# A change to a kernel

A Trainium2 kernel in Tile for eight cores. Each change is traced through the code before it is run; then its result is given, and at the end why.

## The inputs

From the reference program:

~~~python
kernel_name = 'mk_prb_d1_jaxref_r8_cb12b9'
~~~

The reference program's inputs, by name, type and shape, before any split over the cores:

~~~text
L0_attn_x: bfloat16 [2, 1024, 128]
L0_attn_wq: bfloat16 [128, 1024]
L0_attn_wk_down: bfloat16 [128, 64]
L0_attn_wv_down: bfloat16 [128, 64]
L0_attn_wk_up: bfloat16 [32, 128]
L0_attn_wv_up: bfloat16 [32, 128]
L0_attn_wo: bfloat16 [1024, 128]
L0_ffn_Wqkv: bfloat16 [6, 128, 3072]
L0_ffn_q_scale: bfloat16 [6, 64]
L0_ffn_k_scale: bfloat16 [6, 64]
L0_ffn_Wo: bfloat16 [6, 1024, 128]
L0_ffn_ln_g: bfloat16 [6, 128]
L0_ffn_ln_b: bfloat16 [6, 128]
L0_ffn_W1: bfloat16 [6, 128, 682]
L0_ffn_b1: bfloat16 [6, 682]
L0_ffn_W2: bfloat16 [6, 341, 128]
L0_ffn_b2: bfloat16 [6, 128]
~~~

## The kernel

This version passes the check below. Parts that the changes do not touch are left out, as marked.

~~~python
import ml_dtypes
import numpy as np
import concourse.bass as bass
from concourse import mybir
ACT = mybir.ActivationFunctionType
OP = mybir.AluOpType
AXX = mybir.AxisListType.X
F32 = mybir.dt.float32
BF = mybir.dt.bfloat16
I32 = mybir.dt.int32
DEPTH = 6
NEG = -1.0e30
# ... lines 13 to 17 left out
def _rot_consts():
    half = np.arange(0, 64, 2, dtype=np.float64)
    inv = 1.0 / 10000.0 ** (half / 64)
    base = (half + 0.4 * 64) / (1.4 * 64)
    def rot(pos, sgn):
# ... lines 23 to 34 left out
    st = [rot(r, 1) for r in range(32)] + [rot(c, -1) for c in range(32)] + [rot(c - 32, -1) for c in range(32)]
    return _bf(np.stack(st, axis=1))
def _small_consts():
    ident = np.eye(128)
# ... lines 39 to 48 left out
    cat = np.concatenate([ident, ones, cent, blk2, id32, mask], axis=1)
# ... lines 50 to 53 left out
    per = []
    for j in range(4):
        m = np.where(kk[None, :] <= 32 * j + q[:, None], 0.0, NEG)
        per.append(np.concatenate([mask0[j], np.tile(m, (4, 1)), m.T, np.full((128, 2), 0.0 if j == 0 else 1.0)], axis=1))
    return _bf(cat), _bf(np.stack(per, 0))
class Psum:
    __slots__ = ("t", "bank", "left", "cls")
    def __init__(self, cls):
        self.t = None
        self.bank = None
        self.left = 0
        self.cls = cls
class Op:
    __slots__ = ("eng", "fn", "table", "lat", "fill", "succ", "ndep", "ready", "level", "banks", "src", "idx")
class Planner:
    LAT = 185.0
    SWITCH = 1283.0
# ... lines 71 to 76 stand in the diff
        self.readers = {}
        self.banks = banks
        self.warm = warm
    def op(self, eng, fn, r=(), w=(), table=None, lat=0.0, fill=False):
        o = Op()
        o.eng, o.fn, o.table, o.lat, o.fill = eng, fn, table, lat, fill
        o.succ, o.ndep, o.ready, o.banks, o.src = [], 0, 0.0, [], set()
        o.idx = len(self.ops)
        for k in list(r) + list(w):
            p = k[0] if isinstance(k, tuple) else k
            if isinstance(p, Psum) and p not in o.banks:
                o.banks.append(p)
                p.left += 1
        for k in r:
            x = self.writer.get(k)
            if x is not None:
                o.src.add(x)
            self.readers.setdefault(k, []).append(o)
        for k in w:
            x = self.writer.get(k)
            if x is not None:
                o.src.add(x)
            for x in self.readers.get(k, ()):
                if x is not o:
                    o.src.add(x)
            self.writer[k] = o
            self.readers[k] = []
        o.ndep = len(o.src)
        for x in o.src:
            x.succ.append(o)
        self.ops.append(o)
        return o
    def gap(self, a, e, f):
        if e == f:
            return 0.0 if e == "pe" else 125.0
        return self.LAT
    def run(self):
# ... lines 114 to 119 stand in the diff
                free[e] = 0.0
        queue = [o for o in self.ops if o.ndep == 0]
        placed = self.placed = {}
        self.cost = {}
        bank_free = [(0.0, b) for b in self.banks]
        held = {"f": 0, "m": 0}
        table = None
        order = []
        def bank_time(o):
            new = [p for p in o.banks if p.bank is None]
# ... lines 130 to 134 left out
        while queue:
            cands = []
            for o in queue:
# ... lines 138 to 141 left out
                for e, c in o.eng.items():
                    st = max(free[e], bt)
                    for x in o.src:
                        xe, end = placed[x.idx]
                        st = max(st, end + x.lat + self.gap(x, xe, e))
# ... lines 147 to 163 left out
            o, e, st, c = pick
# ... lines 165 to 179 left out
            if o.table is not None and e == "act":
                table = o.table
            o.fn(e)
            for p in o.banks:
                p.left -= 1
                if p.left == 0:
                    bank_free.append((end + self.LAT, p.bank))
# ... lines 187 to 191 left out
        assert all(o.idx in placed for o in self.ops)
def kernel(tc, ins, outs):
    nc = tc.nc
    with nc.allow_low_precision(reason="bf16 operands, fp32 accumulation"):
        _body(tc, nc, ins, outs[0])
def _body(tc, nc, ins, out):
    v, s, g, t, sy = nc.vector, nc.scalar, nc.gpsimd, nc.tensor, nc.sync
# ... lines 199 to 204 stand in the diff
    rot_np = _rot_consts()
    cat_np, per_np = _small_consts()
    rot_d = nc.inline_tensor(rot_np, name="rotc")
    cat_d = nc.inline_tensor(cat_np, name="catc")
    per_d = nc.inline_tensor(per_np, name="perc")
    import contextlib
    with contextlib.ExitStack() as es:
        C = es.enter_context(tc.sbuf_pool(name="c", bufs=1))
        PP = es.enter_context(tc.psum_pool(name="pp", bufs=1))
        banks = [PP.tile([128, 512], F32, name=f"bank{i}") for i in range(8)]
        P_ = Planner(banks[:7], lambda: t.matmul(banks[7][:, 0:128], cat[:, 0:128], cat[:, 0:128], start=True, stop=True, skip_group_check=True))
        op = P_.op
        bufs = {}
        def buf(name, shape, dt=BF):
            if name not in bufs:
                bufs[name] = C.tile(shape, dt, name=name)
            return bufs[name]
        def bank(cls="f"):
            return Psum(cls)
        def mm(o, lhsT, rhs, start=True, stop=True, tp=None):
            t.matmul(o, lhsT, rhs, start=start, stop=stop, tile_position=tp, skip_group_check=True)
        def pe(fn, r, w, cols=0, small=0, **kw):
            op({"pe": cols / 1.9 + 18.0 * small}, lambda e: fn(), r, w, **kw)
        def cp(e, o, i):
            if e == "act":
                s.activation(o, i, ACT.Copy)
            elif e == "dve":
                v.tensor_copy(o, i)
            else:
                g.tensor_copy(o, i)
        def evac(o, i, n, r, w, only=None, **kw):
            eng = {"act": 51 + 0.833 * n, "dve": 65 + 1.04 * n}
            if only:
                eng = {only: eng[only]}
            op(eng, lambda e: cp(e, o(), i()), r, w, **kw)
        def dve(fn, cost, r, w, **kw):
            op({"dve": cost}, lambda e: fn(), r, w, **kw)
        def act(fn, cost, r, w, **kw):
            op({"act": cost}, lambda e: fn(), r, w, **kw)
        def load(o, i, nbytes, w):
            def go(e):
                with nc.allow_non_contiguous_dma(reason="parameter loads"):
                    (sy if e == "sp" else s).dma_start(out=o, in_=i)
            op({"sp": max(60.0, nbytes / 335.0)}, go, (), w, lat=1900.0)
        ntag = [0]
        def rsqrt(dst, src, n, key_src, key_dst, op0, s0, op1, s1, tag, fill=False):
            a = buf("rs_a" + tag, [128, n], F32)
            y = buf("rs_y" + tag, [128, n], F32)
            w = buf("rs_w" + tag, [128, n], F32)
            ka, ky, kw_ = "rs_a" + tag, "rs_y" + tag, "rs_w" + tag
            c = 68 + 1.04 * n
            dve(lambda: v.tensor_scalar(a[:], src(), s0, s1, op0, op1), c, [key_src], [ka])
            dve(lambda: v.tensor_single_scalar(w[:].bitcast(I32), a[:].bitcast(I32), 1, OP.arith_shift_right), c, [ka], [kw_])
            dve(lambda: v.tensor_scalar(y[:].bitcast(I32), w[:].bitcast(I32), -1.0, float(0x5F3759DF), OP.mult, OP.add), c, [kw_], [ky])
            for it in range(2):
                dve(lambda: v.tensor_tensor(w[:], y[:], y[:], OP.mult), c, [ky], [kw_])
                dve(lambda: v.scalar_tensor_tensor(w[:], w[:], -0.5, a[:], OP.mult, OP.mult), c, [ka], [kw_])
                if it == 0:
                    dve(lambda: v.scalar_tensor_tensor(y[:], w[:], 1.5, y[:], OP.add, OP.mult), c, [kw_], [ky])
# ... lines 264 to 278 stand in the diff
        id32 = cat[:, 386:418]
        mask = cat[:, 418:482]
        mask0 = per[:, 0:64]
        cm = per[:, 64:192]
        cmT = per[:, 192:224]
        wqkv = [buf(f"wqkv{i}", [128, 2048]) for i in range(2)]
# ... lines 285 to 289 left out
        w1 = [buf(f"w1{l}", [128, 6, 128]) for l in range(DEPTH)]
        w2 = [buf(f"w2{l}", [128, 3, 128]) for l in range(DEPTH)]
        b1r = [buf(f"b1r{l}", [1, 768]) for l in range(2)]
        rotc = buf("rotc", [128, 96, 128])
# ... lines 294 to 296 left out
        X = buf("X", [128, 256], F32)
        xs = [buf(f"xs{i}", [128, 296]) for i in range(2)]
        xm = [buf(f"xm{i}", [128, 264]) for i in range(2)]
        hx_r = [buf(f"hx_r{i}", [128, 8, 34]) for i in range(2)]
        xm_r = [buf(f"xm_r{i}", [128, 8, 2]) for i in range(2)]
        k2 = buf("k2", [128, 8, 9, 64])
# ... lines 303 to 309 stand in the diff
        g.memset(ones2[:], 1.0)
        g.memset(tiny[:], 0.0)
        g.memset(vaug[:, :, :, 32:33], 1.0)
        for l in range(DEPTH):
            g.memset(w1[l][:, 2, 64:128], 0.0)
            g.memset(w1[l][:, 5, 64:128], 0.0)
            g.memset(w2[l][64:128, 2, :], 0.0)
        def load_qkv(l):
            W_ = wqkv[l % 2]
            for c in range(2):
                load(W_[:, 1024 * c : 1024 * c + 1024], ins["L0_ffn_Wqkv"][l, :, 1024 * c : 1024 * c + 1024], 262144, [("wqkv", l % 2, c)])
        def load_rest(l):
            for half in range(2):
                load(b1r[l % 2][0:1, 384 * half : 384 * half + 341], ins["L0_ffn_b1"][l : l + 1, 341 * half : 341 * half + 341], 9000, [("b1r", l % 2, half)])
                load(w1[l][:, 3 * half : 3 * half + 2, :], ins["L0_ffn_W1"][l, :, 341 * half : 341 * half + 256].rearrange("p (c f) -> p c f", c=2), 66000, [("w1", l, half, 0)])
                load(w1[l][:, 3 * half + 2, 0:85], ins["L0_ffn_W1"][l, :, 341 * half + 256 : 341 * half + 341], 40000, [("w1", l, half, 1)])
            load(w2[l][:, 0:2, :], ins["L0_ffn_W2"][l, 0:256, :].rearrange("(c p) d -> p c d", p=128), 100000, [("w2", l, 0)])
            load(w2[l][0:85, 2, :], ins["L0_ffn_W2"][l, 256:341, :], 40000, [("w2", l, 1)])
        for h in range(2):
            load(qs2[64 * h : 64 * h + 64, 0, :], ins["L0_ffn_q_scale"].rearrange("l d -> d l"), 56000, ["qs2"])
            load(qs2[64 * h : 64 * h + 64, 1, :], ins["L0_ffn_k_scale"].rearrange("l d -> d l"), 56000, ["qs2"])
        load_qkv(0)
        load(wvm[:], ins["L0_ffn_Wqkv"][:, :, bass.ds(pid * 128 + 2048, 128)].rearrange("l p d -> p l d"), 400000, ["wvm"])
        load(wom2[:], ins["L0_ffn_Wo"][:, bass.ds(pid * 128, 128), :].rearrange("l p d -> p l d"), 400000, ["wom2"])
        for c in (2, 1, 0):
            load(rotc[:, 32 * c : 32 * c + 32, :], rot_d[:, 32 * c : 32 * c + 32, :], 1064000, [("rotc", c)])
        load(lnp[:, 0, :], ins["L0_ffn_ln_g"].rearrange("l d -> d l"), 112000, ["lnp"])
        load(lnp[:, 1, :], ins["L0_ffn_ln_b"].rearrange("l d -> d l"), 112000, ["lnp"])
        load(b2s[:], ins["L0_ffn_b2"].rearrange("l d -> d l"), 112000, ["b2s"])
# ... lines 339 to 342 left out
        wom = buf("wom", [128, 8, 128])
        load(wup[:, 0:128], ins["L0_attn_wk_up"][:, :], 15000, ["wup"])
        load(wup[:, 128:256], ins["L0_attn_wv_up"][:, :], 15000, ["wup"])
        load(wqm[:], ins["L0_attn_wq"].rearrange("p (h d) -> p h d", h=8), 262144, ["wqm"])
        load(wdn[:, 0:64], ins["L0_attn_wk_down"][:, :], 30000, ["wdn"])
        load(wdn[:, 64:128], ins["L0_attn_wv_down"][:, :], 30000, ["wdn"])
# ... lines 349 to 385 stand in the diff
            v.tensor_copy(qs8[:, 1, :], qs2[:, 1, :])
        dve(scales, 150, ["qs2"], ["qs8"])
        lnf = buf("lnf", [128, 2, DEPTH], F32)
# ... lines 389 to 395 stand in the diff
                with tc.collective(replica_groups=ALL, shared_outs=[dst], sems=1) as cc:
                    (recv,) = cc.sems
                    cc.remote_dma_broadcast_einops(dst, src_, remote_sem=recv, repeat="R p f -> S p R f")
                    cc.wait_inc(recv, 16, acquire=[dst])
            op({"pool": 2500.0}, go, r, w, lat=lat)
        def qk_phase(l, ti):
            par = l % 2
            W_ = wqkv[par]
            xi = xs[par][:, 32 + 128 * ti : 160 + 128 * ti]
            xk = [("xs", par, 0), ("xs", par, 1)] if ti else [("xs", par, "h"), ("xs", par, 0)]
            pss = bank()
            raw = [buf(f"raw{qk}_{ti}", [128, 8, 128]) for qk in range(2)]
            sq = [buf(f"sq{qk}_{ti}", [128, 8, 128]) for qk in range(2)]
            nrm = [buf(f"nrm{qk}_{ti}", [128, 8, 128]) for qk in range(2)]
            rn = buf(f"rn_{ti}", [128, 32])
            for qk in (1, 0):
                for hb in range(2):
                    pp = bank()
                    sl = slice(4 * hb, 4 * hb + 4)
                    def proj(qk=qk, hb=hb, pp=pp):
                        for p in range(4):
                            c = 1024 * qk + 512 * hb + 128 * p
                            mm(pp.t[:, 128 * p : 128 * p + 128], W_[:, c : c + 128], xi)
                    pe(proj, xk + [("wqkv", par, qk)], [pp], 512)
                    kr, ks = ("raw", qk, hb, ti), ("sq", qk, hb, ti)
                    evac(lambda qk=qk, sl=sl: raw[qk][:, sl], lambda pp=pp: pp.t[:].rearrange("p (a t) -> p a t", a=4), 512, [pp], [kr])
                    def square(e, qk=qk, sl=sl):
                        if e == "act":
                            s.activation(sq[qk][:, sl], raw[qk][:, sl], ACT.Square)
                            return
                        (v if e == "dve" else g).tensor_tensor(sq[qk][:, sl], raw[qk][:, sl], raw[qk][:, sl], OP.mult)
                    op({"dve": 335.0, "pool": 1107.0, "act": 478.0}, square, [kr], [ks])
                    def sums(qk=qk, hb=hb):
                        for p in range(4):
                            h0 = 16 * qk + 8 * hb + 2 * p
                            mm(pss.t[:, h0 : h0 + 2], sq[qk][:, 4 * hb + p, :], blk2)
                    pe(sums, [ks], [pss], 0, 4)
            rsqrt(rn[:], lambda: pss.t[:, 0:32], 32, pss, ("rn", ti), OP.max, 1e-24, OP.bypass, 0.0, f"32_{ti}")
            for qk in (1, 0):
                for hb in range(2):
                    pr = bank()
                    sl = slice(4 * hb, 4 * hb + 4)
                    def bcast(qk=qk, hb=hb, pr=pr):
                        for p in range(4):
                            for e in range(2):
# ... lines 441 to 452 stand in the diff
                if which == 0:
                    r4 = buf(f"rt0_{ti}", [128, 32, 32])[:].rearrange("p (a w) c -> p a w c", w=4)
                elif which == 1:
                    r4 = k2[:, :, 4 * ti : 4 * ti + 4, 32:64]
                else:
                    r4 = k2[:, :, 4 * ti + 1 : 4 * ti + 5, 0:32]
                for ch in range(2):
                    pr = bank()
                    def rot(which=which, sv=sv, ch=ch, pr=pr):
                        for c in range(16):
                            cc = 16 * ch + c
                            mm(pr.t[:, 32 * c : 32 * c + 32].rearrange("p (a w) -> p a w", a=8), rotc[:, 32 * which + cc, :], sv[:, :, :, cc])
                    pe(rot, [("nrm", qk, 0, ti), ("nrm", qk, 1, ti), ("rotc", which)], [pr], 0, 25)
                    evac(lambda r4=r4, ch=ch: r4[:, :, :, 16 * ch : 16 * ch + 16], lambda pr=pr: pr.t[:].rearrange("p (c a w) -> p a w c", c=16, a=8), 512, [pr], [("rt", which, ch, ti)])
        def rts(which, ti):
            return [("rt", which, 0, ti), ("rt", which, 1, ti)]
        def att_phase(l, ti):
            par = l % 2
            qr = buf(f"rt0_{ti}", [128, 32, 32])
            xin = xs[par]
            xk = [("xs", par, 0), ("xs", par, 1)] if ti else [("xs", par, "h"), ("xs", par, 0)]
            xt = buf(f"xt_{ti}", [128, 2, 128])
            pxt = bank()
            def xtr():
                for gq in range(4):
                    hf, i2 = gq % 2, gq // 2
                    cw = 128 * ti + 32 * gq
                    mm(pxt.t[64 * hf : 64 * hf + 64, 128 * i2 : 128 * i2 + 128], xin[:, cw : cw + 64], ident, tp=(0, 64 * hf))
            pe(xtr, xk, [pxt], 512)
            evac(lambda: xt[:], lambda: pxt.t[:, 0:256].rearrange("p (i d) -> p i d", i=2), 256, [pxt], [("xt", ti)])
# ... lines 483 to 485 left out
            for e in range(2):
                er = slice(64 * e, 64 * e + 64)
# ... lines 488 to 531 left out
            for i2 in range(2):
                evac(lambda i2=i2: pts[:, i2], lambda i2=i2: PT[i2].t[:], 512, [PT[i2]], [("pts", i2, ti)])
                for hf in range(2):
                    pz = bank()
                    hs_ = slice(64 * hf, 64 * hf + 64)
                    pe(lambda i2=i2, hf=hf, hs_=hs_, pz=pz: mm(pz.t[:], xt[hs_, i2], pts[hs_, i2], tp=(64 * hf, 0)), [("pts", i2, ti), ("xt", ti)], [pz], 512)
                    evac(lambda w_=2 * i2 + hf: zs[:, w_], lambda pz=pz: pz.t[:], 512, [pz], [("zs", 2 * i2 + hf, ti)])
            py = bank()
            wv_ = wvor[l][:].rearrange("p r (h d) -> p (r h) d", h=2)
            for e in range(2):
                def yproj(e=e):
                    for p in range(8):
                        o = 256 * e + 32 * p
                        mm(py.t[:, 0:128].rearrange("p (w c) -> p w c", c=32), wv_[:, 2 * p + e, :], zs[:, :, o : o + 32], e == 0 and p == 0, e == 1 and p == 7)
                pe(yproj, [("zs", i, ti) for i in range(4)] + [("wvor", l)], [py], 1024)
            c = slice(128 * ti, 128 * ti + 128)
# ... lines 548 to 599 stand in the diff
            evac(lambda l=l: wvT[l % 2][:], lambda pw=pw: pw.t[:, 0:128], 128, [pw], [("wvT", l % 2)])
            for h in range(2):
                pw = bank()
                hh = slice(64 * h, 64 * h + 64)
                pe(lambda l=l, h=h, hh=hh, pw=pw: mm(pw.t[:, 0:128], wvT[l % 2][hh, :], wom2[hh, l, :], tp=(64 * h, 0)), [("wvT", l % 2), "wom2"], [pw], 128)
                evac(lambda l=l, h=h: wvos[:, l, 128 * h : 128 * h + 128], lambda pw=pw: pw.t[:, 0:128], 128, [pw], [("wvos", l, h)])
            exchange(wvor[l][:], wvos[:, l, :], [("wvos", l, 0), ("wvos", l, 1)], [("wvor", l)], lat=1800.0)
        for l in range(DEPTH):
            par = l % 2
# ... lines 609 to 613 left out
            def kpcopy(e, par=par):
                cp(e, kp_s[par][:].rearrange("p (a c) -> p a c", c=32), k2[:, :, 8, 0:32])
            op({"dve": 200.0, "act": 270.0, "pool": 336.0}, kpcopy, rts(2, 1), [("kp_s", par)])
            exchange(kp_r[par][:], kp_s[par][:], [("kp_s", par)], [("kp_r", par)])
            dve(lambda par=par: v.tensor_copy(k2[:, :, 0, 0:32], kp_r[par][:, bass.ds(left, 1), :].rearrange("p o (a c) -> p (o a) c", c=32)), 135, [("kp_r", par)], ["kl"])
            att_phase(l, 1)
            att_phase(l, 0)
            exchange(xm_r[par][:], xm[par][:, 256:258], [("xm", par, 1, 1)], [("xm_r", par)])
            dve(
                lambda par=par: v.tensor_scalar(xm[par][64:128, 0:1], xm_r[par][64:128, bass.ds(left, 1), 0:1].rearrange("p o f -> p (o f)"), flag[64:128], None, OP.mult),
                130,
                [("xm_r", par)],
# ... lines 626 to 642 stand in the diff
            mm(ptr.t[:, 0:32], wup[:, 0:128], ident[0:32, 0:32])
            mm(ptr.t[:, 32:64], wup[:, 128:256], ident[0:32, 0:32])
        pe(upT, ["wup", "cat"], [ptr], 64)
        evac(lambda: wupT[:], lambda: ptr.t[:, 0:64], 64, [ptr], ["wupT"])
        wqT = buf("wqT", [128, 8, 128])
        for hb in range(2):
            pw = bank("m")
            def wqt(hb=hb, pw=pw):
                for h in range(4):
                    mm(pw.t[:, 128 * h : 128 * h + 128], wqm[:, 4 * hb + h, :], ident)
            pe(wqt, ["wqm", "cat"], [pw], 512)
            evac(lambda hb=hb: wqT[:, 4 * hb : 4 * hb + 4, :], lambda pw=pw: pw.t[:].rearrange("p (h d) -> p h d", h=4), 512, [pw], [("wqT", hb)])
        wql = buf("wql", [128, 256])
        pw = bank("m")
        def mkwql(pw=pw):
            for h in range(8):
                mm(pw.t[:, 32 * h : 32 * h + 32], wqT[:, h, :], wupT[:, 0:32])
# ... lines 660 to 662 left out
        for hb in range(2):
# ... lines 664 to 667 left out
        for hb in range(2):
# ... lines 669 to 689 left out
        for blk in range(8):
            for gg in range(2):
# ... lines 692 to 694 left out
                z_ = it % 2
# ... lines 696 to 714 left out
                for ch in range(nch):
# ... lines 716 to 725 left out
                    act(
# ... lines 727 to 729 left out
                        [("pt", z_, ch)],
                        table="exp",
                        fill=True,
                    )
                py = bank("m")
                def pvm(pt=pt, gg=gg, blk=blk, py=py):
                    for kb in range(blk + 1):
                        mm(py.t[:, 0:33], pt[:, kb, :], vaug[:, kb, gg, :], kb == 0, kb == blk)
                pe(pvm, [("pt", z_, c_) for c_ in range(nch)] + ["vaug"], [py], 0, 2 * (blk + 1))
                dve(lambda rd=rd, py=py: v.reciprocal(rd[:], py.t[:, 32:33]), 71, [py], [("rd", z_)])
                dve(lambda yl=yl, py=py, rd=rd: v.tensor_scalar(yl[:], py.t[:, 0:32], rd[:], None, OP.mult), 158, [py, ("rd", z_)], [("yl", z_)])
                pe(lambda yl=yl, py=py: mm(py.t[0:32, 128:256], yl[:], ident), [("yl", z_)], [py], 128)
                evac(lambda gg=gg, blk=blk: ylT[:, gg, blk], lambda py=py: py.t[0:32, 128:256].rearrange("p (h q) -> p h q", q=32), 128, [py] + [("slot", z_, c_) for c_ in range(2)], [("ylT", gg, blk)])
        mine_a = buf("mine_a", [128, 256])
        pa = bank("m")
        def pam():
            for h in range(8):
# ... lines 747 to 784 stand in the diff
            P_.run()
~~~

## The check

Each version is built for the chip and then run in the instruction-level simulator with its race detector on. The run must end, and the outputs must be finite and agree with the reference within bounds. A version can fail by a data race, a semaphore race, a deadlock, NaN or inf, wrong values, a read of memory that it has not written, or a refusal by the build. The simulator fills memory that was never written with NaN and refuses most reads of bytes that still belong to an earlier tile. Tile gives a tile its slot at its first write; tiles of one tag take their slots in the order in which the code first writes them, while other ready work may be reordered; a deadlock over slots is found when the kernel is built. The race detector takes semaphore waits and drains, with what follows from them, as order. Queue order serves between TensorE's matmuls and transposes, except in the row-tile case below; on another engine it does not order a compute instruction's write after an earlier compute instruction's read, whatever the distance. It also counts as data races, when nothing orders them, two engines on one PSUM bank and 32-partition quadrant, reads included; two matmuls from different row tiles of one tiling mode into one bank and quadrant; and two Pool instructions in which different Q7 cores both read or both write the same 16 partitions, the cores being counted from each operand's start partition. A wait on an engine's compute instruction covers its earlier compute instructions. Most reads of SBUF or PSUM bytes last written under another tensor's name are refused, padding included.

## Change 1, to the kernel above

~~~diff
--- before.py
+++ after.py
@@ -71,6 +71,7 @@
     SLACK = 60.0
     KEEP = 0.8
     nwarm = 0
+    noise = None
     def __init__(self, banks, warm):
         self.ops = []
         self.writer = {}
@@ -114,6 +115,9 @@
         for o in reversed(self.ops):
             c = min(o.eng.values()) + o.lat
             o.level = c + max([x.level + self.LAT * (set(x.eng) != set(o.eng) or "pe" not in o.eng) for x in o.succ], default=0.0)
+        if self.noise:
+            for o in self.ops:
+                o.level += self.noise[1].uniform(-1, 1) * self.noise[0]
         free = {}
         for o in self.ops:
             for e in o.eng:
@@ -199,6 +203,9 @@
     pid = sy.partition_id()
     j_sy = pid % 4
     b_sy = pid // 4
+    pida = s.partition_id()
+    j_ac = pida % 4
+    b_ac = pida // 4
     pidv = v.partition_id()
     jv = pidv % 4
     left = (pidv + 7) % 8
@@ -264,15 +271,16 @@
                 else:
                     dve(lambda: v.scalar_tensor_tensor(dst, w[:], 1.5, y[:], OP.add, OP.mult), c, [kw_, ky], [key_dst])
         x = ins["L0_attn_x"]
-        xl = buf("xl", [128, 8, 128])
-        sy.dma_start(out=xl[:], in_=x[bass.ds(b_sy, 1), :, :].rearrange("o (n p) d -> p (o n) d", p=128))
+        xo = buf("xo", [128, 3, 128])
+        sy.dma_start(out=xo[:, 0:2, :], in_=x[bass.ds(b_sy, 1), bass.ds(j_sy * 256, 256), :].rearrange("o (n p) d -> p (o n) d", p=128))
+        s.dma_start(out=xo[:, 2, :], in_=x[bass.ds(b_ac, 1), bass.ds((j_ac * 256 + 896) % 1024, 128), :].rearrange("o p d -> (o p) d"))
         cat = buf("cat", [128, cat_np.shape[1]])
         s.dma_start(out=cat[:], in_=cat_d[:, :])
         per = buf("per", [128, per_np.shape[2]])
         sy.dma_start(out=per[:], in_=per_d[bass.ds(j_sy, 1), :, :].rearrange("o p f -> p (o f)"))
-        op({"sp": 1.0}, lambda e: None, (), ["xl"], lat=4500.0)
+        op({"sp": 1.0}, lambda e: None, (), ["xo"], lat=3500.0)
         op({"sp": 1.0}, lambda e: None, (), ["cat"], lat=3000.0)
-        op({"sp": 1.0}, lambda e: None, (), ["per"], lat=5000.0)
+        op({"sp": 1.0}, lambda e: None, (), ["per"], lat=4000.0)
         ident = cat[:, 0:128]
         ones = cat[:, 128:256]
         blk2 = cat[:, 384:386]
@@ -303,7 +311,7 @@
         kp_s = [buf(f"kp_s{i}", [128, 256]) for i in range(2)]
         kp_r = [buf(f"kp_r{i}", [128, 8, 256]) for i in range(2)]
         vaug = buf("vaug", [128, 8, 2, 33])
-        ones2 = buf("ones2", [1, 128])
+        ones2 = buf("ones2", [1, 256])
         tiny = buf("tiny", [1, 2])
         for a in xs + xm + b1r:
             g.memset(a[:], 0.0)
@@ -349,37 +357,49 @@
         load_qkv(1)
         load(wom[:], ins["L0_attn_wo"].rearrange("(h d) o -> d h o", d=128), 400000, ["wom"])
         load_rest(1)
-        mv = buf("mv", [128, 8, 2], F32)
-        st = buf("st", [128, 8, 6], F32)
-        rst = buf("rst", [128, 8], F32)
-        xnt = buf("xnt", [128, 8, 128])
-        xnT = buf("xnT", [128, 1024])
-        for i in range(8):
-            dve(lambda i=i: v.bn_stats(st[:, i, :], xl[:, i, :]), 202, ["xl"], [("st", i)])
-        for i in range(8):
-            dve(lambda i=i: v.bn_aggr(mv[:, i, :], st[:, i, :]), 75, [("st", i)], ["mv"])
-        rsqrt(rst[:], lambda: mv[:, :, 1], 8, "mv", "rst", OP.mult, 1.0, OP.add, 1e-5, "8")
-        for i in range(8):
-            dve(lambda i=i: v.tensor_scalar(xnt[:, i, :], xl[:, i, :], mv[:, i, 0:1], rst[:, i : i + 1], OP.subtract, OP.mult), 223, ["xl", "mv", "rst"], [("xnt", i)])
-        for hb in range(2):
-            px = bank()
-            for i in range(4):
-                pe(lambda hb=hb, i=i, px=px: mm(px.t[:, 128 * i : 128 * i + 128], xnt[:, 4 * hb + i, :], ident), [("xnt", 4 * hb + i), "cat"], [px], 128)
-            evac(lambda hb=hb: xnT[:, 512 * hb : 512 * hb + 512], lambda px=px: px.t[:], 512, [px], [("xnT", hb)])
-        xnTk = [("xnT", 0), ("xnT", 1)]
+        def rstd_of(dst, var, n, r, w):
+            op({"pool": 100.0 + 160.0 * n}, lambda e: g.tensor_scalar(dst, var, 1e-5, -0.5, OP.add, OP.pow), r, w)
+        def norm_in(src_t, key, n, tag, fill):
+            mv = buf("mv" + tag, [128, n, 2], F32)
+            st = buf("st" + tag, [128, n, 6], F32)
+            rst = buf("rst" + tag, [128, n], F32)
+            xnt = buf("xnt" + tag, [128, n, 128])
+            for i in range(n):
+                dve(lambda i=i: v.bn_stats(st[:, i, :], src_t[:, i, :]), 202, [key], [("st" + tag, i)], fill=fill)
+                dve(lambda i=i: v.bn_aggr(mv[:, i, :], st[:, i, :]), 75, [("st" + tag, i)], ["mv" + tag], fill=fill)
+            rstd_of(rst[:], mv[:, :, 1], n, ["mv" + tag], ["rst" + tag])
+            for i in range(n):
+                dve(lambda i=i: v.tensor_scalar(xnt[:, i, :], src_t[:, i, :], mv[:, i, 0:1], rst[:, i : i + 1], OP.subtract, OP.mult), 223, [key, "mv" + tag, "rst" + tag], [("xnt" + tag, i)], fill=fill)
+            return xnt
         flag = buf("flag", [128, 1], F32)
         dve(lambda: v.tensor_copy(flag[:], per[:, 224:225]), 70, ["per"], ["flag"])
+        xno = norm_in(xo, "xo", 3, "o", False)
+        pxo = [bank(), bank()]
+        for i in range(3):
+            pe(lambda i=i: mm(pxo[i // 2].t[:, 128 * (i % 2) : 128 * (i % 2) + 128], xno[:, i, :], ident), [("xnto", i), "cat"], [pxo[i // 2]], 128)
+        evac(lambda: xs[0][0:64, 32:288], lambda: pxo[0].t[0:64, 0:256], 256, [pxo[0]], [("xs", 0, 0), ("xs", 0, 1)], only="dve")
+        evac(lambda: xs[0][64:128, 33:289], lambda: pxo[0].t[64:128, 0:256], 256, [pxo[0]], [("xsu", 0)], only="act")
+        op({"pe": 1.0}, lambda e: None, [("xsu", 0)], [("xs", 0, 0), ("xs", 0, 1)])
+        evac(lambda: X[:], lambda: pxo[0].t[:, 0:256], 256, [pxo[0]], [("X", 0), ("X", 1)])
+        def halo0():
+            v.tensor_scalar(xs[0][0:64, 0:32], pxo[1].t[0:64, 96:128], flag[0:64], None, OP.mult)
+            v.tensor_scalar(xs[0][64:128, 0:33], pxo[1].t[64:128, 95:128], flag[64:128], None, OP.mult)
+        dve(halo0, 280, [pxo[1], "flag"], [("xs", 0, "h")])
+        xnTk = [("xnT", 0), ("xnT", 1)]
+        def norm_all():
+            xl = buf("xl", [128, 8, 128])
+            def go(e):
+                sy.dma_start(out=xl[:], in_=x[bass.ds(b_sy, 1), :, :].rearrange("o (n p) d -> p (o n) d", p=128))
+            op({"sp": 800.0}, go, (), ["xl"], lat=1900.0)
+            xnt = norm_in(xl, "xl", 8, "a", True)
+            for hb in range(2):
+                px = bank("m")
+                for i in range(4):
+                    pe(lambda hb=hb, i=i, px=px: mm(px.t[:, 128 * i : 128 * i + 128], xnt[:, 4 * hb + i, :], ident), [("xnta", 4 * hb + i), "cat"], [px], 128)
+                evac(lambda hb=hb: xnT[:, 512 * hb : 512 * hb + 512], lambda px=px: px.t[:], 512, [px], [("xnT", hb)])
+            dve(lambda: v.tensor_copy(xq[:], xnT[:].rearrange("p (n k) -> p n k", n=8)[:, :, bass.ds(jv * 32, 32)]), 200, xnTk, ["xq"], fill=True)
+        xnT = buf("xnT", [128, 1024])
         xq = buf("xq", [128, 8, 32])
-        hs = ((jv + 3) % 4) * 256
-        def halo0():
-            v.tensor_scalar(xs[0][0:64, 0:32], xnT[0:64, bass.ds(hs + 224, 32)], flag[0:64], None, OP.mult)
-            v.tensor_scalar(xs[0][64:128, 0:33], xnT[64:128, bass.ds(hs + 223, 33)], flag[64:128], None, OP.mult)
-        def first_xs():
-            v.tensor_copy(xs[0][0:64, 32:288], xnT[0:64, bass.ds(jv * 256, 256)])
-            v.tensor_copy(xs[0][64:128, 33:289], xnT[64:128, bass.ds(jv * 256, 256)])
-        dve(first_xs, 300, xnTk, [("xs", 0, 0), ("xs", 0, 1)])
-        dve(halo0, 200, xnTk + ["flag"], [("xs", 0, "h")])
-        dve(lambda: v.tensor_copy(X[:], xnT[:, bass.ds(jv * 256, 256)]), 250, xnTk, [("X", 0), ("X", 1)])
         qs8 = buf("qs8", [128, 2, DEPTH], F32)
         def scales():
             v.tensor_scalar(qs8[:, 0, :], qs2[:, 0, :], 8.0, None, OP.mult)
@@ -389,7 +409,6 @@
         dve(lambda: v.tensor_copy(lnf[:], lnp[:]), 80, ["lnp"], ["lnf"])
         b2f = buf("b2f", [128, DEPTH], F32)
         dve(lambda: v.tensor_copy(b2f[:], b2s[:]), 75, ["b2s"], ["b2f"])
-        dve(lambda: v.tensor_copy(xq[:], xnT[:].rearrange("p (n k) -> p n k", n=8)[:, :, bass.ds(jv * 32, 32)]), 200, xnTk, ["xq"], fill=True)
         mine = buf("mine", [128, 256])
         def exchange(dst, src_, r, w, lat=900.0):
             def go(e):
@@ -441,12 +460,22 @@
                                 h0 = 16 * qk + 8 * hb + 2 * p + e
                                 mm(pr.t[64 * e : 64 * e + 64, 128 * p : 128 * p + 128], rn[:, h0 : h0 + 1].broadcast_to([128, 64]), ident, tp=(0, 64 * e))
                     pe(bcast, [("rn", ti)], [pr], 512)
-                    dve(
-                        lambda qk=qk, sl=sl, pr=pr: v.scalar_tensor_tensor(nrm[qk][:, sl], raw[qk][:, sl], qs8[:, qk, l : l + 1], pr.t[:].rearrange("p (a t) -> p a t", a=4), OP.mult, OP.mult),
-                        663,
-                        [pr, ("raw", qk, hb, ti), "qs8"],
-                        [("nrm", qk, hb, ti)],
-                    )
+                    kn = ("nrm", qk, hb, ti)
+                    if hb == 0:
+                        dve(
+                            lambda qk=qk, sl=sl, pr=pr: v.scalar_tensor_tensor(nrm[qk][:, sl], raw[qk][:, sl], qs8[:, qk, l : l + 1], pr.t[:].rearrange("p (a t) -> p a t", a=4), OP.mult, OP.mult),
+                            663,
+                            [pr, ("raw", qk, hb, ti), "qs8"],
+                            [kn],
+                        )
+                    else:
+                        act(
+                            lambda qk=qk, sl=sl, pr=pr: s.activation(nrm[qk][:, sl], pr.t[:].rearrange("p (a t) -> p a t", a=4), ACT.Copy, scale=qs8[:, qk, l : l + 1]),
+                            571,
+                            [pr, "qs8"],
+                            [kn],
+                        )
+                        dve(lambda qk=qk, sl=sl: v.tensor_tensor(nrm[qk][:, sl], nrm[qk][:, sl], raw[qk][:, sl], OP.mult), 335, [("raw", qk, hb, ti)], [kn])
             for which in (2, 1, 0):
                 qk = 1 if which else 0
                 sv = nrm[qk][:].rearrange("p a (w c) -> p a w c", c=32)
@@ -548,52 +577,72 @@
             dve(lambda: v.tensor_tensor(X[:, c], X[:, c], py.t[:, 0:128], OP.add), 202, [py], [("X", ti)])
             evac(lambda: xm[par][0:64, 128 * ti : 128 * ti + 128], lambda: X[0:64, c], 128, [("X", ti)], [("xm", par, ti, 0)], only="dve")
             evac(lambda: xm[par][64:128, 128 * ti + 1 : 128 * ti + 129], lambda: X[64:128, c], 128, [("X", ti)], [("xm", par, ti, 1)], only="act")
-        def ffn_phase(l, ti):
+        def ffn_phase(l):
             par = l % 2
             xmid = xm[par]
-            c = slice(128 * ti, 128 * ti + 128)
-            xk = [("xm", par, ti, 0), ("xm", par, ti, 1), ("xm", par, "h") if ti == 0 else ("xm", par, 0, 1)]
-            T_ = f"_{ti}"
             pc = bank()
-            pe(lambda: mm(pc.t[:, 0:128], xmid[:, c], ident), xk, [pc], 128)
-            st_ = buf("fst" + T_, [128, 6], F32)
-            mv_ = buf("fmv" + T_, [128, 2], F32)
-            rstd = buf("frs" + T_, [128, 1], F32)
-            xc = buf("fxc" + T_, [128, 128])
-            xn = buf("fxn" + T_, [128, 128])
-            dve(lambda: v.bn_stats(st_[:], pc.t[:, 0:128]), 202, [pc], ["fst" + T_])
-            dve(lambda: v.bn_aggr(mv_[:], st_[:]), 75, ["fst" + T_], ["fmv" + T_])
-            rsqrt(rstd[:], lambda: mv_[:, 1:2], 1, "fmv" + T_, "frs" + T_, OP.mult, 1.0, OP.add, 1e-5, "1" + T_)
-            dve(lambda: v.tensor_scalar(xc[:], pc.t[:, 0:128], mv_[:, 0:1], rstd[:], OP.subtract, OP.mult), 202, [pc, "fmv" + T_, "frs" + T_], ["fxc" + T_])
+            mv_ = buf("fmv", [128, 2, 2], F32)
+            rstd = buf("frs", [128, 2], F32)
+            xc = buf("fxc", [128, 256])
+            xn = buf("fxn", [128, 256])
+            for ti in (1, 0):
+                st_ = buf(f"fst{ti}", [128, 6], F32)
+                c = slice(128 * ti, 128 * ti + 128)
+                xk = [("xm", par, ti, 0), ("xm", par, ti, 1), ("xm", par, "h") if ti == 0 else ("xm", par, 0, 1)]
+                pe(lambda c=c: mm(pc.t[:, c], xmid[:, c], ident), xk, [pc], 128)
+            for ti in (1, 0):
+                st_ = buf(f"fst{ti}", [128, 6], F32)
+                c = slice(128 * ti, 128 * ti + 128)
+                dve(lambda st_=st_, c=c: v.bn_stats(st_[:], pc.t[:, c]), 202, [pc], [("fst", ti)])
+                dve(lambda st_=st_, ti=ti: v.bn_aggr(mv_[:, ti, :], st_[:]), 75, [("fst", ti)], [("fmv", ti)])
+            rstd_of(rstd[:], mv_[:, :, 1], 2, [("fmv", 0), ("fmv", 1)], ["frs"])
             pn = bank()
-            pe(lambda: mm(pn.t[:, 0:128], xc[:], ident), ["fxc" + T_], [pn, "pnk" + T_], 128)
-            dve(lambda: v.tensor_scalar(xn[:], pn.t[:, 0:128], lnf[:, 0, l : l + 1], lnf[:, 1, l : l + 1], OP.mult, OP.add), 202, [pn, "lnf"], ["fxn" + T_])
-            gl = buf("gl" + T_, [128, 3, 128])
-            hh = buf("hh" + T_, [128, 3, 128])
-            pb = [bank(), bank()]
-            for half in (1, 0):
-                def biasmm(half=half):
-                    for f in range(3):
-                        mm(pb[half].t[:, 128 * f : 128 * f + 128], b1r[par][:, 384 * half + 128 * f : 384 * half + 128 * f + 128], ones2[0:1, :], f == 0, False)
-                def wmm(half=half):
-                    for f in range(3):
-                        mm(pb[half].t[:, 128 * f : 128 * f + 128], w1[l][:, 3 * half + f, :], xn[:], False, True)
-                pe(biasmm, [("b1r", par, half), "pnk" + T_], [pb[half]], 384)
-                pe(wmm, ["fxn" + T_, ("w1", l, half, 0), ("w1", l, half, 1)], [pb[half]], 384)
-            act(lambda: s.activation(gl[:], pb[1].t[:, 0:384].rearrange("p (a t) -> p a t", a=3), ACT.Gelu), 371, [pb[1]], ["gl" + T_], table="gelu")
-            dve(lambda: v.tensor_tensor(hh[:], gl[:], pb[0].t[:, 0:384].rearrange("p (a t) -> p a t", a=3), OP.mult), 465, ["gl" + T_, pb[0]], ["hh" + T_])
+            for ti in (1, 0):
+                c = slice(128 * ti, 128 * ti + 128)
+                dve(lambda c=c, ti=ti: v.tensor_scalar(xc[:, c], pc.t[:, c], mv_[:, ti, 0:1], rstd[:, ti : ti + 1], OP.subtract, OP.mult), 319, [pc, ("fmv", ti), "frs"], [("fxc", ti)])
+                pe(lambda c=c: mm(pn.t[:, c], xc[:, c], ident), [("fxc", ti)], [pn, "pnk"], 128)
+            def scaled(e):
+                if e == "dve":
+                    v.tensor_scalar(xn[:], pn.t[:, 0:256], lnf[:, 0, l : l + 1], lnf[:, 1, l : l + 1], OP.mult, OP.add)
+                else:
+                    s.activation(xn[:], pn.t[:, 0:256], ACT.Identity, bias=lnf[:, 1, l : l + 1], scale=lnf[:, 0, l : l + 1])
+            op({"dve": 455.0, "act": 450.0}, scaled, [pn, "lnf"], ["fxn"])
+            gl = buf("gl", [128, 3, 256])
+            hh = buf("hh", [128, 3, 256])
+            pb = [bank() for _ in range(3)]
+            place = {3: (0, 0), 4: (0, 1), 5: (1, 0), 2: (1, 1), 0: (2, 0), 1: (2, 1)}
+            order = ((3, 4), (5, 2), (0, 1))
+            def region(f):
+                b_, o_ = place[f]
+                return pb[b_].t[:, 256 * o_ : 256 * o_ + 256]
+            for b_, fs in enumerate(order):
+                def biasmm(fs=fs):
+                    for f in fs:
+                        mm(region(f), b1r[par][:, 128 * f : 128 * f + 128], ones2[0:1, :], f == fs[0], False)
+                pe(biasmm, [("b1r", par, 0), ("b1r", par, 1), "pnk"], [pb[b_]], 512)
+            for b_, fs in enumerate(order):
+                def wmm(fs=fs):
+                    for f in fs:
+                        mm(region(f), w1[l][:, f, :], xn[:], False, True)
+                pe(wmm, ["fxn"] + [("w1", l, h_, z_) for h_ in range(2) for z_ in range(2)], [pb[b_]], 512)
+            act(lambda: s.activation(gl[:, 0:2, :], pb[0].t[:].rearrange("p (a t) -> p a t", a=2), ACT.Gelu), 478, [pb[0]], [("gl", 0)], table="gelu")
+            act(lambda: s.activation(gl[:, 2, :], pb[1].t[:, 0:256], ACT.Gelu), 264, [pb[1]], [("gl", 1)], table="gelu")
+            dve(lambda: v.tensor_tensor(hh[:, 0:2, :], gl[:, 0:2, :], pb[2].t[:].rearrange("p (a t) -> p a t", a=2), OP.mult), 602, [("gl", 0), pb[2]], [("hh", 0)])
+            dve(lambda: v.tensor_tensor(hh[:, 2, :], gl[:, 2, :], pb[1].t[:, 256:512], OP.mult), 335, [("gl", 1), pb[1]], [("hh", 1)])
             py2 = bank()
-            def w2mm():
-                for f in range(3):
-                    mm(py2.t[:, 0:128], w2[l][:, f, :], hh[:, f, :], f == 0, f == 2)
-            pe(w2mm, ["hh" + T_, ("w2", l, 0), ("w2", l, 1)], [py2], 384)
+            def w2mm(fs):
+                for f in fs:
+                    mm(py2.t[:, 0:256], w2[l][:, f, :], hh[:, f, :], f == 0, f == 2)
+            pe(lambda: w2mm((0, 1)), [("hh", 0), ("w2", l, 0)], [py2], 512)
+            pe(lambda: w2mm((2,)), [("hh", 1), ("w2", l, 1)], [py2], 256)
             if l == DEPTH - 1:
-                dve(lambda: v.scalar_tensor_tensor(mine[:, c], py2.t[:, 0:128], b2f[:, l : l + 1], X[:, c], OP.add, OP.add), 230, [py2, ("X", ti), "b2f"], [("mine", ti)])
+                dve(lambda: v.scalar_tensor_tensor(mine[:], py2.t[:, 0:256], b2f[:, l : l + 1], X[:], OP.add, OP.add), 396, [py2, ("X", 0), ("X", 1), "b2f"], ["mine"])
                 return
-            dve(lambda: v.scalar_tensor_tensor(X[:, c], py2.t[:, 0:128], b2f[:, l : l + 1], X[:, c], OP.add, OP.add), 230, [py2, "b2f"], [("X", ti)])
+            dve(lambda: v.scalar_tensor_tensor(X[:], py2.t[:, 0:256], b2f[:, l : l + 1], X[:], OP.add, OP.add), 396, [py2, "b2f"], [("X", 0), ("X", 1)])
             nx, np_ = xs[1 - par], 1 - par
-            evac(lambda: nx[0:64, 32 + 128 * ti : 160 + 128 * ti], lambda: X[0:64, c], 128, [("X", ti)], [("xs", np_, ti), ("xsa", np_, ti)], only="dve")
-            evac(lambda: nx[64:128, 33 + 128 * ti : 161 + 128 * ti], lambda: X[64:128, c], 128, [("X", ti)], [("xs", np_, ti), ("xsb", np_, ti)], only="act")
+            dve(lambda: v.tensor_copy(nx[0:64, 32:288], X[0:64, :]), 202, [("X", 0), ("X", 1)], [("xs", np_, 0), ("xs", np_, 1), ("xsa", np_)])
+            act(lambda: s.activation(nx[64:128, 33:289], X[64:128, :], ACT.Copy), 307, [("X", 0), ("X", 1)], [("xsb", np_)])
+            op({"pe": 1.0}, lambda e: None, [("xsb", np_)], [("xs", np_, 0), ("xs", np_, 1)])
         for l in range(DEPTH):
             pw = bank()
             pe(lambda l=l, pw=pw: mm(pw.t[:, 0:128], wvm[:, l, :], ident), ["wvm", "cat"], [pw], 128)
@@ -626,17 +675,17 @@
                 [("xm", par, "h")],
             )
             act(lambda: s.activation(tiny[0:1, 0:1], tiny[0:1, 1:2], ACT.Gelu), 60, [("xm", par, 0, 1), ("xm", par, 1, 1)], ["tiny"], table="gelu")
-            ffn_phase(l, 1)
-            ffn_phase(l, 0)
+            ffn_phase(l)
             if l < DEPTH - 1:
-                act(lambda: s.activation(tiny[0:1, 0:1], tiny[0:1, 1:2], ACT.Exp), 60, ["gl_0", "gl_1"], ["tiny"], table="exp")
+                act(lambda: s.activation(tiny[0:1, 0:1], tiny[0:1, 1:2], ACT.Exp), 60, [("gl", 0), ("gl", 1)], ["tiny"], table="exp")
                 nx, np_ = xs[1 - par], 1 - par
-                exchange(hx_r[np_][:], nx[:, 256:290], [("xsa", np_, 1), ("xsb", np_, 1)], [("hx_r", np_)])
+                exchange(hx_r[np_][:], nx[:, 256:290], [("xsa", np_), ("xsb", np_)], [("hx_r", np_)])
                 def halo(nx=nx, np_=np_):
                     hv = hx_r[np_][:, bass.ds(left, 1), :].rearrange("p o f -> p (o f)")
                     v.tensor_scalar(nx[0:64, 0:32], hv[0:64, 0:32], flag[0:64], None, OP.mult)
                     v.tensor_scalar(nx[64:128, 0:33], hv[64:128, 0:33], flag[64:128], None, OP.mult)
                 dve(halo, 280, [("hx_r", np_), "flag"], [("xs", np_, "h")])
+        norm_all()
         wupT = buf("wupT", [128, 64])
         ptr = bank("m")
         def upT():
@@ -747,38 +796,36 @@
                 mm(pa.t[:, 0:256].rearrange("p (n q) -> p n q", q=32), wvo[:, h, :], ylT[:, h // 4, :, h % 4, :], h == 0, h == 7)
         pe(pam, [("ylT", gg, blk) for gg in range(2) for blk in range(8)] + [("wvo", 0), ("wvo", 1)], [pa], 2048)
         evac(lambda: mine_a[:], lambda: pa.t[:, 0:256], 256, [pa], ["mine_a"])
-        xall = buf("xall", [128, 16, 128])
-        load(xall[:], x.rearrange("b (n p) d -> p (b n) d", p=128), 1000000, ["xall"])
+        xall = buf("xall", [128, 4, 4, 128])
+        for q4 in range(4):
+            load(xall[:, q4], x[q4 // 2, 512 * (q4 % 2) : 512 * (q4 % 2) + 512, :].rearrange("(p n) d -> p n d", n=4), 131072, [("xall", q4)])
         ev_a = buf("ev_a", [128, 8, 256])
         ev_f = buf("ev_f", [128, 8, 256])
         exchange(ev_a[:], mine_a[:], ["mine_a"], ["ev_a"], lat=2000.0)
-        exchange(ev_f[:], mine[:], [("mine", 0), ("mine", 1)], ["ev_f"], lat=2000.0)
-        ea = buf("ea", [128, 2, 8, 4, 32])
+        exchange(ev_f[:], mine[:], ["mine"], ["ev_f"], lat=2000.0)
+        ea = buf("ea", [128, 2, 1024])
         for b in range(2):
             def eac(e, b=b):
-                cp(e, ea[:, b].rearrange("p n j q -> p j n q"), ev_a[:, 4 * b : 4 * b + 4, :].rearrange("p j (n q) -> p j n q", n=8))
+                cp(e, ea[:, b, :].rearrange("p (n j q) -> p j n q", n=8, j=4), ev_a[:, 4 * b : 4 * b + 4, :].rearrange("p j (n q) -> p j n q", n=8))
             op({"dve": 400.0, "act": 900.0}, eac, ["ev_a"], [("ea", b)])
-        ot = buf("ot", [128, 16, 128])
+        ot = buf("ot", [128, 4, 4, 128])
         for q4 in range(4):
             po = bank()
-            def tra(q4=q4, po=po):
-                for i in range(4):
-                    tt = 4 * q4 + i
-                    mm(po.t[:, 128 * i : 128 * i + 128], ea[:, tt // 8, tt % 8].rearrange("p j q -> p (j q)"), ident, i == 0, False)
-            def trf(q4=q4, po=po):
-                for i in range(4):
-                    tt = 4 * q4 + i
-                    b, blk = tt // 8, tt % 8
-                    r, half = 4 * b + blk // 2, blk % 2
-                    mm(po.t[:, 128 * i : 128 * i + 128], ev_f[:, r, 128 * half : 128 * half + 128], ident, False, True)
-            pe(tra, [("ea", q4 // 2), ("mine", 0), ("mine", 1)], [po], 512)
+            b, hf = q4 // 2, q4 % 2
+            def tra(q4=q4, po=po, b=b, hf=hf):
+                mm(po.t[:], ident, xall[:, q4].rearrange("p n d -> p (n d)"), True, False)
+                for n in range(4):
+                    mm(po.t[:, 128 * n : 128 * n + 128], ea[:, b, 512 * hf : 512 * hf + 512].rearrange("p (c n) -> p n c", n=4)[:, n, :], ident, False, False)
+            def trf(po=po, b=b, hf=hf):
+                for n in range(4):
+                    for h in range(2):
+                        r = 4 * b + 2 * hf + h
+                        mm(po.t[64 * h : 64 * h + 64, 128 * n : 128 * n + 128], ev_f[:, r, :].rearrange("p (c n) -> p n c", n=4)[:, n, :], ident, False, True, (0, 64 * h))
+            pe(tra, [("ea", b), ("xall", q4), "mine"], [po], 1024)
             pe(trf, ["ev_f"], [po], 512)
-            dve(lambda q4=q4, po=po: v.tensor_tensor(ot[:, 4 * q4 : 4 * q4 + 4, :], po.t[:].rearrange("p (n d) -> p n d", n=4), xall[:, 4 * q4 : 4 * q4 + 4, :], OP.add), 598, [po, "xall"], [("ot", q4)])
-            def store(e, q4=q4):
-                (sy, s)[q4 % 2].dma_start(
-                    out=out[q4 // 2, 512 * (q4 % 2) : 512 * (q4 % 2) + 512, :].rearrange("(n p) d -> p n d", p=128),
-                    in_=ot[:, 4 * q4 : 4 * q4 + 4, :],
-                )
+            evac(lambda q4=q4: ot[:, q4], lambda po=po: po.t[:].rearrange("p (n d) -> p n d", n=4), 512, [po], [("ot", q4)])
+            def store(e, q4=q4, b=b, hf=hf):
+                sy.dma_start(out=out[b, 512 * hf : 512 * hf + 512, :].rearrange("(p n) d -> p n d", n=4), in_=ot[:, q4])
             op({"sp": 100.0}, store, [("ot", q4)], [("out", q4)])
         E = mybir.EngineType
         with tc.manual_schedule(engines={E.PE, E.Activation, E.DVE, E.SP}):
~~~

### Trace

1. Hunks in order.
 - Planner: `noise = None` and an `if self.noise:` branch over `o.level`.
 - `pida`, `j_ac`, `b_ac` on the ACT queue.
 - `xl` load replaced by `xo` [128,3,128] through two DMAs; planner latencies altered.
 - `ones2` grows from [1,128] to [1,256].
 - `rstd_of` (Pool) and `norm_in` added; first `xs`, `X` and halo now come from PSUM banks `pxo`; the whole-batch norm moves into `norm_all`.
 - `xq` copy moved into `norm_all`.
 - `nrm` for `hb == 1` goes through ACT and then DVE.
 - `ffn_phase` covers 256 columns at once: banks `pc`, `pn`, three `pb`, `py2`; buffers `gl`, `hh` [128,3,256].
 - Layer loop: one ffn call, new keys; `norm_all()` follows the loop.
 - Tail: `xall`, `ea`, `ot` reshaped, residual added in PSUM, token order `(p n)`.

2. Planner noise. `noise` is None in the class and no printed line sets it, so the branch is skipped.

3. Own rows. `xo[:, 0:2, :]` takes 256 rows from `j_sy * 256`, split as n=2, p=128. For j=0 these are rows 0..255; for j=3, 768..1023. The third block starts at `(j_ac * 256 + 896) % 1024`: j=0 gives 896, j=1 gives 128, j=2 gives 384, j=3 gives 640. Each run of 128 ends at or before 1024. Every actual value is in bounds. Whether the builder bounds the modulo as 1023 and objects to 1023+128 is not shown; the real values cannot exceed 896.

4. Halo. The old source was columns 224..255 of the preceding 256-token block. The new block is the last 128 tokens of that block, so 224 becomes 96 and 223 becomes 95: `pxo[1].t[0:64, 96:128]` and `[64:128, 95:128]`, widths 32 and 33. Token i=2 goes to `pxo[1]`, columns 0..127. Correct. At j=0 the block wraps to rows 896 on, but the per-core flag is 0.0 there, as before.

5. Do ACT and DVE collide on `pxo[0]`? One evac reads partitions 0..63 on DVE, another 64..127 on ACT: disjoint quadrants. The third, `evac(lambda: X[:], lambda: pxo[0].t[:, 0:256]`, reads all partitions on either engine, and the planner puts no edge between readers. The Trainium skill counts reads against reads in one bank and quadrant as a collision. Tile's bank tracker, however, serializes every same-bank pair of two engines within a tensor, and each bank is one tensor `bank{i}`. `manual_schedule` fixes engine orders, while no printed line takes over the semaphores. The pair is ordered.

6. First `xs` keys. The ACT half writes `("xsu", 0)`; the empty PE op reads it and writes `("xs", 0, 0)` and `("xs", 0, 1)`. Planner readers therefore follow both halves. The real byte dependencies belong to Tile, since ops are emitted after their producers in planner order. Columns 32..287 and 33..288 do not meet the halo's 0..31 and 0..32 in their respective partition halves.

7. `rstd_of`: Pool `tensor_scalar` with add 1e-5 and pow -0.5. Inputs are `mv[:, :, 1]` and `mv_[:, :, 1]`, in SBUF fp32; outputs are SBUF fp32. Pool touches no PSUM. All operands start at partition 0, so core k keeps its own partitions. Variance is nonnegative, so the base is positive and no NaN arises. The Trainium skill does not say whether Pool takes pow; no printed line forbids it. All n `bn_aggr` ops write key `"mv" + tag` in a chain, so the Pool read follows the last.

8. `nrm` for hb=1. ACT computes `pr * qs8` using a [128,1] fp32 scale pointer; the Trainium skill allows a per-partition scale. DVE then multiplies in place by `raw`. `kn` is in both write lists, so the DVE op follows ACT. One additional bf16 rounding is small against bf16 operands.

9. FFN entry. `pc` holds columns 128..255 then 0..127. Each is a single start=True matmul; the second clears bits but not data, so the first half survives. `bn_stats` reads one half each; `mv_[:, ti, :]` and `rstd[:, ti]` match it. `pn` works alike, and `scaled` depends on both through `pn`. Its ACT form uses Identity with bias and scale, equal to the DVE multiply-add.

10. FFN biases. Bank 0 holds f=3 and 4, bank 1 f=5 and 2, bank 2 f=0 and 1, at 256 fp32 each, 512 per bank. In `biasmm` the start flag is `f == fs[0]`: the first clears the bank's bits, the second finds clear bits and overwrites. Is a later `wmm` interrupted by another start in that bank? The three banks are distinct `Psum` objects and no further start is written into them; `wmm` uses False. `b1r` column 128*f equals the old 384*half+128*f. `ones2[0:1, :]` is 256 wide and memset over the whole new shape.

11. Gating. `gl[:, 0:2]` is Gelu of f=3,4; `gl[:, 2]` of f=5. `hh[:, 0:2]` multiplies by bank 2 (f=0,1), and `hh[:, 2]` by `pb[1].t[:, 256:512]` (f=2). Pairs 3-0, 4-1, 5-2 match the old half 1 by half 0. ACT and DVE both read `pb[1]`, but the DVE read follows `("gl", 1)`. `w2mm` starts at f=0 in the first op and ends at f=2 in the second, chained by `py2`.

12. FFN exit. `mine` and `X` are written over 256 columns with both X keys. `nx` halves go to DVE and ACT; `xsa`, `xsb` gate the exchange, and the PE join covers `xs` readers. Column 289 read by the exchange was memset.

13. Bank supply. FFN needs pc and pn, then three pb, then py2; pc is released after both `tensor_scalar` ops and pn after `scaled`. At most six of seven are named. `bank` is taken only by ready ops. `norm_all`'s `px` needs only loads, DVE and Pool work, none of which holds a bank. The left-out class limits cannot be tested; no circular need appears in printed lines.

14. `norm_all`. `xnT` and `xq` are bound before its call, and `("xnT", hb)` has writers ahead of the attention setup that follows. `xl` is loaded through `load`-like `go` before `bn_stats`. Whether a left-out line reads `xnT` earlier is not shown; the attention work starts after this call.

15. Tail. `mm(po.t[:], ident, xall[:, q4]...)` puts token 512*hf+4p+n at partition p, column block n, with start True. `ea` is flattened `(n j q)`, so its column is blk*128+32j+q, the token within the batch; the lhsT with stride 4 picks token 4c+n. For `trf`, rank r=4b+2hf+h holds 256 tokens; 64 strided columns go to partitions 64h..64h+63, again token 512hf+256h+4c+n. For q4=3, h=1: r=7, tokens 768..1023 of batch 1. All agree with `out` viewed as `(p n)`.

16. Tail accumulation. Only the first matmul starts; the rest accumulate on set bits. The `trf` tiles are (0,0) and (0,64): column tiles on one row tile, disjoint partitions. This is not the row-tile clash. `ident`, `xall` and `ea` are bf16 and start at partition 0.

17. Space. New: `xo` and `xnto` 768 B each, `ones2` +256 B, small statistics; the old `rs_*` buffers of tags 8 and 1 go away, and `gl`, `hh`, `xall`, `ea` keep their byte totals. Growth is about 2 KiB; the total cannot be formed.

18. Weighing. No certain fault is found. The riskiest new access is the full-partition `X` read of `pxo[0]` beside the ACT and DVE reads, closed by Tile's same-bank serialization. Residual doubt lies in the builder's view of the modulo slice and of Pool pow. The forecast is that the version passes.

Verdict before the run: it passes the check (chance of passing: 77 in 100).

### Result

The version was refused by the build.

~~~text
AssertionError: tensor_scalar on nc.gpsimd: op0=add and op1=pow must each be one of bypass, add, subtract, mult, max, min, is_equal, is_gt, is_ge, is_le, is_lt, the Pool engine's TENSOR_SCALAR op set (neuron-cc: NCC_IXCG966 "Instruction engine check failed (Pool)"; a bit-vector op pair is a Vector-engine-only form there, NCC_IBIR766). not_equal and the bit-vector ops run on nc.vector.tensor_scalar; divide, pow, mod and abs_max on neither engine's tensor_scalar
~~~

## Trying a fix

The build refuses a `tensor_scalar` on `nc.gpsimd` with `op0=add` and `op1=pow`: the Pool set it lists has add but no pow. Only `g.tensor_scalar(dst, var, 1e-5, -0.5, OP.add, OP.pow)` in `rstd_of` gives that pair. The change added this helper and dropped the `rsqrt` calls with tags "8" and "1". It serves `norm_in` for three and eight blocks, and `ffn_phase` for two columns, so one body holds every printed use. The message rules pow out on the Vector engine too, so changing engine alone cannot serve. A repair must supply (variance + 1e-5)^-0.5 from allowed operations, ordered after all variances. The kernel's `rsqrt` does this with shift, mult and add on DVE. Its first op takes one key, while the FFN passes two `fmv` keys, so it must accept a list.

~~~diff
--- before.py
+++ after.py
@@ -261,5 +261,5 @@
             ka, ky, kw_ = "rs_a" + tag, "rs_y" + tag, "rs_w" + tag
             c = 68 + 1.04 * n
-            dve(lambda: v.tensor_scalar(a[:], src(), s0, s1, op0, op1), c, [key_src], [ka])
+            dve(lambda: v.tensor_scalar(a[:], src(), s0, s1, op0, op1), c, key_src if isinstance(key_src, list) else [key_src], [ka])
             dve(lambda: v.tensor_single_scalar(w[:].bitcast(I32), a[:].bitcast(I32), 1, OP.arith_shift_right), c, [ka], [kw_])
             dve(lambda: v.tensor_scalar(y[:].bitcast(I32), w[:].bitcast(I32), -1.0, float(0x5F3759DF), OP.mult, OP.add), c, [kw_], [ky])
@@ -359,5 +359,5 @@
         load_rest(1)
         def rstd_of(dst, var, n, r, w):
-            op({"pool": 100.0 + 160.0 * n}, lambda e: g.tensor_scalar(dst, var, 1e-5, -0.5, OP.add, OP.pow), r, w)
+            rsqrt(dst, lambda: var, n, r, w[0], OP.mult, 1.0, OP.add, 1e-5, w[0])
         def norm_in(src_t, key, n, tag, fill):
             mv = buf("mv" + tag, [128, n, 2], F32)
~~~

No pow remains, and the substituted sequence is the one the passing kernel used, with shapes [128,3], [128,8] and [128,2]. Three tags, `rsto`, `rsta` and `frs`, add nine fp32 buffers, 156 bytes of payload per partition before padding. The planner waits for both variance keys. The direct `xo` DMAs were traced before `P_.run()`, so their modulo slice probably builds. Unrun FFN, `nrm` and tail lines may still hide a fault; passing is likelier than not. Chance of passing: 77 in 100.

The patched version was refused by the build.

~~~text
ValueError: Not enough space for pool "c" with 208.9375 kb per partition, max_allocated=0 in MemoryType.SB. There was 207.8740234375 kb per partition left
Pool allocated at kernel.py:219
~~~

### A second try, on top of the first

The run shows the first fault gone: the pow refusal has given way to a space refusal it hid. Pool "c" wants 208.9375 kb per partition and 207.8740234375 kb are left, 1.0634765625 kb (1089 bytes) too much. The change brings `xo` and `xnto`, 3*128*2 = 768 bytes each, 256 more for `ones2`, and small statistics. The first patch's nine buffers hold 156 bytes, too few to explain it alone, and replace nine dropped ones. A repair must free at least 1089 bytes. `norm_in` keeps a normalised copy beside each source: `xnta` 2048 bytes, `xnto` 768. After statistics a block is read only by its own `tensor_scalar`, and `rst` follows every `bn_aggr`. Normalising in place therefore loses nothing and frees 2816 bytes, without forcing `xo` and `xl` to share.

~~~diff
--- before.py
+++ after.py
@@ -364,5 +364,5 @@
             st = buf("st" + tag, [128, n, 6], F32)
             rst = buf("rst" + tag, [128, n], F32)
-            xnt = buf("xnt" + tag, [128, n, 128])
+            xnt = src_t
             for i in range(n):
                 dve(lambda i=i: v.bn_stats(st[:, i, :], src_t[:, i, :]), 202, [key], [("st" + tag, i)], fill=fill)
~~~

Removing 2.75 kb brings the pool to 206.1875 kb, under 207.8740234375. The in-place write has the same dtype and elements as its input, and every `bn_stats` precedes it through `mv` and `rst`; Tile orders the byte accesses, and the PE reads keep their `xnt` keys. No printed line reads `xo` or `xl` again as raw data. The remaining risk is a race or wrong value in code that has not yet been simulated. Chance of passing: 80 in 100.

The patched version passed the check.

The run confirms that both refusals are gone and that the outputs agree with the reference in the simulator; the patched version was not run on a chip. The patches cure both faults. They give up the reciprocal square root on Pool, which `rsqrt` now does on DVE, and the separate normalised copies. The in-place line was not tested apart from the `rsqrt` patch. No other printed line needs the same mend.

## Why change 1 failed

The rule is the builder's, on the ALU operations that one instruction form may carry on one engine. Before the change the norms kept to it through `rsqrt`, a Vector-engine chain of shift, multiply and add. The second rule is also the builder's: the pool's named buffers must fit each partition together, whatever their order of use. Before the change `xo`, `xnto` and the wider `ones2` were absent.

On a chip. The build refuses this version, so no program exists and nothing reaches a chip.

The trace in hindsight. Step 7 went wrong. It found the instruction, wrote "no printed line forbids it" and moved on, so the legality of a new operation was closed on the absence of a rule. Step 18 kept "Pool pow" only as residual doubt.

The printed diff held a warning: in the norms the change replaced `rsqrt`, built from `arith_shift_right`, `0x5F3759DF` and two refinement rounds, by one Pool instruction, and no printed line of the earlier kernel used `OP.pow`. That made the operation untested there. It did not prove a refusal, since the permitted set appears only in the message.

Step 17 was right to put the growth at about 2 KiB and to say that no total could be formed. 768 B each for `xo` and `xnto` and 256 B for `ones2` make 1792 B before the statistics. Step 18 then left space out of its doubts, although an unknown total and a known growth are an open risk. The first try showed it as the second fault, and the patched version removes both `xnt` buffers.

To carry over. When a change brings in a `tensor_scalar` on the Pool or the Vector engine, check each of op0 and op1 against that instruction's permitted set on that engine, which on both leaves out `pow`; and when it adds buffers to a pool whose total is unknown, count that growth among the doubts.
